# A change to a kernel

A Trainium2 kernel in raw Bass for eight cores. Each change is traced through the code before it is run; then its result is given, and at the end why.

## The inputs

From the reference program:

~~~python
kernel_name = 'mk_sandwich_d1_jaxref_1024_f1374e'
def setup_inputs(seed: int = 0):
    np.random.seed(seed)
    _w = jnp.asarray
    def _L0_attn_setup():
        import math
        import jax, jax.numpy as jnp
        import numpy as np
        D_MODEL = 1024
        N_HEADS = 16
        D_K = D_MODEL // N_HEADS
        EPS = 1e-06
        def _kernel_feats(data, P):
            norm = 1.0 / math.sqrt(math.sqrt(D_K))
            proj = jnp.einsum('bhnd,fd->bhnf', data * norm, P)
            return jax.nn.relu(proj) + 1e-06
        key = jax.random.key(seed)
        ks = jax.random.split(key, 10)
        B, N = (4, 8192)
        s = 1.0 / math.sqrt(D_MODEL)
        inp = {'x': jax.random.normal(ks[0], (B, N, D_MODEL), jnp.float32), 'Wq': jax.random.normal(ks[1], (D_MODEL, D_MODEL), jnp.float32) * s, 'bq': jnp.zeros((D_MODEL,), jnp.float32), 'Wk': jax.random.normal(ks[2], (D_MODEL, D_MODEL), jnp.float32) * s, 'bk': jnp.zeros((D_MODEL,), jnp.float32), 'Wv': jax.random.normal(ks[3], (D_MODEL, D_MODEL), jnp.float32) * s, 'bv': jnp.zeros((D_MODEL,), jnp.float32), 'Wo': jax.random.normal(ks[4], (D_MODEL, D_MODEL), jnp.float32) * s, 'bo': jnp.zeros((D_MODEL,), jnp.float32), 'P': jax.random.normal(ks[5], (D_K, D_K), jnp.float32)}
        return inp
    _L0_attn_in = _L0_attn_setup()
    def _L0_ffn_setup():
        import jax, jax.numpy as jnp
        import numpy as np
        MANT_BITS = 8
        _PWL_X = jnp.linspace(-4.0, 4.0, 33, dtype=jnp.float32)
        _PWL_Y = 0.5 * _PWL_X * (1.0 + jax.lax.erf(_PWL_X / jnp.sqrt(jnp.float32(2.0))))
        def float2fix(x, mantissa_bits):
            s = jnp.float32(2.0 ** mantissa_bits)
            q = jnp.round(x * s) / s
            return x + jax.lax.stop_gradient(q - x)
        def pwlin_gelu_basic(x, mantissa_bits_in, mantissa_bits_out):
            xq = float2fix(x, mantissa_bits_in)
            y = jnp.interp(xq, _PWL_X, _PWL_Y)
            y = jnp.where(xq > 4.0, xq, jnp.where(xq < -4.0, jnp.float32(0.0), y))
            return float2fix(y, mantissa_bits_out)
        key = jax.random.key(seed)
        k_x, k_w1, k_b1, k_w2, k_b2 = jax.random.split(key, 5)
        dim, ff_dim = (1024, 4096)
        B, S = (32, 512)
        sc1 = 1.0 / np.sqrt(dim)
        sc2 = 1.0 / np.sqrt(ff_dim)
        return {'x': jax.random.normal(k_x, (B, S, dim), dtype=jnp.float32), 'w1': jax.random.uniform(k_w1, (dim, ff_dim), jnp.float32, -sc1, sc1), 'b1': jax.random.uniform(k_b1, (ff_dim,), jnp.float32, -sc1, sc1), 'w2': jax.random.uniform(k_w2, (ff_dim, dim), jnp.float32, -sc2, sc2), 'b2': jax.random.uniform(k_b2, (dim,), jnp.float32, -sc2, sc2)}
    _L0_ffn_in = _L0_ffn_setup()
    _d = {
        "L0_attn_x": _L0_attn_in["x"],
        "L0_attn_Wq": _L0_attn_in["Wq"],
        "L0_attn_bq": _L0_attn_in["bq"],
        "L0_attn_Wk": _L0_attn_in["Wk"],
        "L0_attn_bk": _L0_attn_in["bk"],
        "L0_attn_Wv": _L0_attn_in["Wv"],
        "L0_attn_bv": _L0_attn_in["bv"],
        "L0_attn_Wo": _L0_attn_in["Wo"],
        "L0_attn_bo": _L0_attn_in["bo"],
        "L0_attn_P": _L0_attn_in["P"],
        "L0_ffn_w1": _L0_ffn_in["w1"],
        "L0_ffn_b1": _L0_ffn_in["b1"],
        "L0_ffn_w2": _L0_ffn_in["w2"],
        "L0_ffn_b2": _L0_ffn_in["b2"],
    }
    _x0 = _d["L0_attn_x"]
    _d["L0_attn_x"] = jax.random.normal(jax.random.fold_in(jax.random.key(seed), 1), (32, 2048, 1024), dtype=_x0.dtype)
    del _x0
    return _d
~~~

## The kernel

This version passes the check below. Parts that the changes do not touch are left out, as marked.

~~~python
import contextlib
import numpy as np
import ml_dtypes
import concourse.bass as bass
import concourse.mybir as mybir
from concourse.bass_utils import run_bass_kernel_spmd
F32 = mybir.dt.float32
BF16 = mybir.dt.bfloat16
I32 = mybir.dt.int32
AF = mybir.ActivationFunctionType
ALU = mybir.AluOpType
BFNP = ml_dtypes.bfloat16
B, N, D, H, DK, FF = 32, 2048, 1024, 16, 64, 4096
NCORES = 8
BCORE = B // NCORES
NT = BCORE * N // 128
NBLK = NT // 2
NQ = 8
LAG = 3
CNORM = float(DK ** -0.25)
EPS_LN = 1e-5
EPS_ATT = 1e-6
MAGIC = 49152.0
class Prog:
    ENGS = ("T", "V", "S", "G", "Y")
    def __init__(self, nc, es):
        self.nc, self.es = nc, es
        self.sem, self.count = {}, {}
        self.ops = {e: [] for e in self.ENGS}
        self.seen = {e: {} for e in self.ENGS}
        for e in ("T", "V", "S", "G"):
            self.semaphore(e)
    def semaphore(self, name):
        if name not in self.sem:
            self.sem[name] = self.es.enter_context(self.nc.semaphore("s_" + name))
            self.count[name] = 0
        return self.sem[name]
    def emit(self, eng, fn, waits, sig, step, own):
        sem = self.semaphore(sig) if sig else None
# ... lines 40 to 53 left out
        def run(h):
            for s, v in (todo[:-1] if own else todo):
                h.wait_ge(s, v)
            ins = fn(h)
            if own and todo:
                ins.wait_op(todo[-1][0], todo[-1][1], "sem-ge")
            if sem is not None:
                ins.then_inc(sem, step)
        self.ops[eng].append(run)
        return tok
    def V(self, fn, *waits, own=True):
        return self.emit("V", fn, waits, "V", 1, own)
    def S(self, fn, *waits, own=True):
        return self.emit("S", fn, waits, "S", 1, own)
    def G(self, fn, *waits):
        return self.emit("G", fn, waits, "G", 1, True)
    def T(self, fn, *waits, sig=False):
        return self.emit("T", fn, waits, "T" if sig else None, 1, False)
    def dma(self, eng, sig, out, in_, *waits):
        return self.emit(eng, lambda h: h.dma_start(out=out, in_=in_), waits, sig, 16, False)
    def done(self, eng, sig):
        n = self.count[sig]
        s = self.sem[sig]
        self.ops[eng].append(lambda h: h.wait_ge(s, n))
def build_program():
    nc = bass.Bass("TRN2", target_bir_lowering=False)
    def inp(name, shape, dt=F32):
        return nc.dram_tensor(name, shape, dt, kind="ExternalInput").ap()
# ... lines 82 to 87 left out
    w2_d = inp("w2_d", [FF, D])
    pbd_d = inp("pbd_d", [128, 128])
    bk_d = inp("bk_d", [128, 8])
    bq_d = inp("bq_d", [128, 8])
    bvb_d = inp("bvb_d", [128, D])
    b1_d = inp("b1_d", [128, 32])
    bo3_d = inp("bo3_d", [3, D])
    b23_d = inp("b23_d", [3, D])
    msk3_d = inp("msk3_d", [3, 2])
    sel_d = inp("sel_d", [48, D], BF16)
    idb_d = inp("idb_d", [128, 128], BF16)
    mskb_d = inp("mskb_d", [128, 128], BF16)
    msk16_d = inp("msk16_d", [128, 128], BF16)
    yout = nc.dram_tensor("yout", [BCORE, N, D], F32, kind="ExternalOutput").ap()
    qscr = nc.dram_tensor("qscr", [NBLK, 128, 8, 256], BF16).ap()
    mscr = nc.dram_tensor("mscr", [BCORE, 128, 8 * D], BF16).ap()
    w2scr = nc.dram_tensor("w2scr", [128, 32 * D], BF16).ap()
# ... lines 105 to 107 left out
    with es:
        p = Prog(nc, es)
        base = 16512
        KB = 1024
        def sb(name, kb, cols, dt):
            off = base + int(kb * KB)
            return nc.alloc_sbuf_tensor_at(name, [128, cols], dt, offset=off, align_bytes=32)[:]
# ... lines 115 to 138 left out
        mst = [sb(f"mst{i}", k, D, BF16) for i, k in enumerate((192.5, 194.5, 136, 138, 140, 142))]
        mskb = sb("mskb", 196.5, 128, BF16)
        msk16 = sb("msk16", 196.75, 128, BF16).rearrange("p (c j) -> p c j", j=16)
        pbf = sb("pbf", 197, 128, F32)
        pbb = sb("pbb", 197.5, 128, BF16)
        bqn = sb("bqn", 197.75, 8, F32)
        msk3 = sb("msk3", 197.875, 4, F32)
        bkn = sb("bkn", 198, 8, F32)
        bkx = sb("bkx", 184.25, D, F32)
        bo3 = sb("bo3", 188.5, D, F32)
        b23 = sb("b23", 192.5, D, F32)
        msb = sb("msb", 64, 8 * D, BF16)
        w2r = [sb(f"w2r{i}", k, 2 * D, BF16) for i, k in enumerate((80, 84, 88, 92, 190.5, 194.5))]
        y0b = [sb(f"y0b{i}", 96 + 4 * i, D, F32) for i in range(2)]
        y1b = [sb(f"y1b{i}", 104 + 4 * i, D, F32) for i in range(2)]
        rr = [sb(f"rr{i}", 112 + 4 * i, D, F32) for i in range(2)]
        kbuf = [sb(f"kbuf{i}", 120 + 4 * i, D, I32) for i in range(2)]
        jbi = [sb(f"jbi{i}", 148 + 4 * i, D, I32) for i in range(2)]
        jbf = [a.bitcast(F32) for a in jbi]
        segb = sb("segb", 172.25, D, I32)
        qf = [sb(f"qf{i}", k, 8 * 256, BF16).rearrange("p (c j) -> p c j", j=256)
              for i, k in enumerate((176.25, 164))]
# ... lines 161 to 164 left out
        hilo = sb("hilo", 147, 256, BF16)
        yb = [sb(f"yb{i}", k, D, BF16) for i, k in enumerate((184.25, 186.25, 188.5))]
        sel = sb("sel", 198.5, D, BF16)
        b2row = sb("b2row", 200.5, D, BF16)
        junk = sb("junk", 202.5, D, BF16)
        idb = sb("idb", 204.5, 128, BF16)
        one = sb("one", 204.75, 128, BF16)
# ... lines 172 to 174 left out
        rsA = sb("rsA", 206.5, NT, F32)
        st = sb("st", 206.75, 96, F32)
        b1s = sb("b1s", 207.125, 32, F32)
        chs = sb("chs", 207.25, 8, F32)
        cst = sb("cst", 207.3125, 8, F32)
        e3 = sb("e3", 207.375, 128, BF16)
        c_half, c_q, c_seg, c_mag = (cst[:, k:k + 1] for k in range(4))
        bk = [es.enter_context(nc.psum_tensor(f"bk{i}", [128, 512], F32)) for i in range(8)]
        bk = [b[:] for b in bk]
        psT = bk[4].bitcast(BF16)
        def chunks(ap, n=4):
            return ap.rearrange("p (c j) -> p c j", c=n)
        t_x = {}
        rows = lambda a: a.rearrange("(c p) d -> p c d", p=128)
        seg3 = lambda a, n: a.rearrange("p (c d) -> p c d", c=n)
        def load_w(name, k, dst, src, *w):
            return p.dma("Y", f"{name}{k}", seg3(dst, 8)[:, 2 * k:2 * k + 2, :],
                         rows(src)[:, 2 * k:2 * k + 2, :], *w)
        def cast_w(k, dst, src, t_src):
            a, b = (slice((2 * k + i) * D, (2 * k + i + 1) * D) for i in range(2))
            return [p.V(lambda v: v.tensor_copy(out=dst[:, a], in_=src[:, a]), t_src),
                    p.S(lambda s: s.copy(out=dst[:, b], in_=src[:, b]), t_src)]
        for out, src in ((pbf, pbd_d), (idb, idb_d), (bqn, bq_d), (bkn, bk_d)):
            t_c0 = p.dma("Y", "c0", out, src)
        t_x[0] = p.dma("Y", "x0", xr[0], xtile[0])
        t_wk = [load_w("lk", k, wkf, wk_n) for k in range(4)]
        t_x[1] = p.dma("Y", "x1", xr[1], xtile[1])
        t_wv = [load_w("lv", k, wvf, wv_t) for k in range(4)]
        for t in range(2, 4):
            t_x[t] = p.dma("Y", f"x{t}", xr[t], xtile[t])
        t_one = p.V(lambda v: v.memset(one, 1.0))
        t_z = p.V(lambda v: v.memset(e3, 0.0))
        t_z = p.V(lambda v: v.memset(e3[64:67], 1.0), t_z)
        t_z = p.V(lambda v: v.memset(b2row, 0.0))
        t_z = p.V(lambda v: v.memset(sel, 0.0))
        for col, val in ((c_half, -0.5), (c_q, 0.25), (c_seg, -31.5 / 64.0), (c_mag, MAGIC)):
            t_cst = p.V(lambda v, col=col, val=val: v.memset(col, val))
        for i in range(2):
# ... lines 213 to 219 left out
        def ln_stats(t):
            c = 12 * (t % 2)
            s6 = st[:, c:c + 12]
            a = p.V(lambda v: v.bn_stats(out=s6[:, 0:6], in_=xr[t % 4][:, 0:512]), t_x[t], t_mv.get(t - 2))
            b = p.V(lambda v: v.bn_stats(out=s6[:, 6:12], in_=xr[t % 4][:, 512:1024]))
            return b, s6
# ... lines 226 to 234 left out
        def ln_apply(t):
            t_xn[t] = p.V(lambda v: v.tensor_scalar(
                out=xn[t % 2], in0=xr[t % 4], scalar1=mv[:, 2 * t:2 * t + 1],
                scalar2=rsA[:, t:t + 1], op0=ALU.subtract, op1=ALU.mult),
                t_mv[t], t_rs[t], t_tp.get(t - 2))
        def load_x(t):
            t_x[t] = p.dma("Y", f"x{t % 4}", xr[t % 4], xtile[t], t_xn[t - 4])
        t_qmm = {}
        def ln_transpose(t, free):
            for c in range(8):
                tt = p.T(lambda e, c=c: e.transpose(psT[:, c * 128:c * 128 + 128],
                                                    in_=xn[t % 2][:, c * 128:c * 128 + 128],
                                                    identity=idb),
                         *((t_xn[t], free) if c == 0 else ()), sig=(c == 7))
            t_tp[t] = tt
        def ln_evac(t):
            q = (t % 4) * 128
            t_te[t] = p.V(lambda v: v.tensor_copy(out=xnT[(t // 4) % 2][:, :, q:q + 128],
                                                  in_=chunks(psT, 8)),
                          t_tp[t], t_qmm.get(t // 4 - 2))
        def ln_transpose_dma(t):
            q = (t % 4) * 128
            t_te[t] = p.emit("Y", lambda h: h.dma_start_transpose(
                out=xnT[(t // 4) % 2][:, :, q:q + 128], in_=xn[t % 2]),
                (t_xn[t], t_qmm.get(t // 4 - 2)), f"t{t % 2}", 16, False)
            t_tp[t] = t_te[t]
        t_fe = {}
        def fold(name, hf, src, dst, banks, t_src, ev):
            for d in range(8):
                n = hf * 8 + d
                i = banks[n % len(banks)]
                for c in range(4):
                    o = (hf * 4 + c) * D + d * 128
                    tt = p.T(lambda e, o=o, c=c, i=i: e.matmul(
                        bk[i][:, c * 128:c * 128 + 128], lhsT=src[:, o:o + 128], rhs=pbb,
                        start=(c == 0), stop=(c == 3)),
                        *((*t_src[4 * hf:4 * hf + 4], t_pbb, *t_free.get(i, ())) if c == 0 else ()),
                        sig=(c == 3))
                out = dst[:, d * D + hf * 512:d * D + hf * 512 + 512]
                if ev[n % len(ev)] == "S":
                    t_free[i] = [p.S(lambda s, out=out, i=i: s.copy(out=out, in_=bk[i]), tt)]
                else:
                    t_free[i] = [p.V(lambda v, out=out, i=i: v.tensor_copy(out=out, in_=bk[i]), tt)]
                t_fe[name] = [*t_fe.get(name, ())[-1:], *t_free[i]]
            return tt
# ... lines 280 to 288 left out
        for hf in range(2):
# ... lines 290 to 303 left out
        ln_apply(1)
        for t in range(4, 6):
            load_x(t)
        for out, src in ((msk3[64:67, 0:2], msk3_d), (bo3[64:67], bo3_d),
                         (b23[64:67], b23_d), (b1s, b1_d),
                         (mskb, mskb_d), (msk16, msk16_d.rearrange("p (c j) -> p c j", j=16))):
            t_c1 = p.dma("Y", "c1", out, src)
        t_sel = p.dma("Y", "c2", sel[0:48], sel_d, t_z)
        t_wq = [load_w("lq", k, wqf, wq_n, *t_wkc[2 * k:2 * k + 2]) for k in range(4)]
        def split3(src, out, t_row):
            a = src[64:67]
            h = junk[64:67]
            tt = None
            for k in range(2):
                tt = p.V(lambda v: v.tensor_copy(out=h, in_=a), tt, t_row)
                tt = p.V(lambda v, k=k: v.scalar_tensor_tensor(
                    out=a, in0=h, scalar=msk3[64:67, k:k + 1], in1=a, op0=ALU.mult, op1=ALU.add), tt)
            return p.V(lambda v: v.tensor_copy(out=out[64:67], in_=a), tt)
        def bias_rows():
            s1 = st[64:67, 90:91]
            b1 = p.V(lambda v: v.tensor_scalar(out=b1s, in0=b1s, scalar1=256.0, scalar2=None,
                                               op0=ALU.mult), t_c1)
            r = p.V(lambda v: v.reduce_sum(out=s1, in_=bo3[64:67], axis=mybir.AxisListType.X))
            r = p.V(lambda v: v.tensor_scalar(out=s1, in0=s1, scalar1=-1.0 / D, scalar2=None,
                                              op0=ALU.mult), r)
            r = p.V(lambda v: v.tensor_scalar(out=bo3[64:67], in0=bo3[64:67], scalar1=s1,
                                              scalar2=None, op0=ALU.add), r)
            r = split3(bo3, sel, r)
            return b1, split3(b23, b2row, r)
        t_ka, t_kf, t_ve, t_qe, t_kv, t_kve, t_qs = {}, {}, {}, {}, {}, {}, {}
        def k_proj(t):
            for hf in range(2):
                for d in range(8):
                    tt = p.T(lambda e, d=d, hf=hf: e.matmul(
                        bk[hf], lhsT=xnT[(t // 4) % 2][:, d, (t % 4) * 128:(t % 4) * 128 + 128],
                        rhs=wkp[:, d * D + hf * 512:d * D + hf * 512 + 512],
                        start=(d == 0), stop=(d == 7)),
                        *((t_te[t], *t_fe["k"], *t_free[hf]) if d == 0 else ()), sig=(d == 7))
                t_ka[(t, hf)] = p.V(lambda v, hf=hf: v.tensor_tensor(
                    out=kf[t % 2][:, hf * 512:hf * 512 + 512], in0=bk[hf],
                    in1=bkb[:, hf * 512:hf * 512 + 512], op=ALU.add),
                    tt, t_bkb, t_kv.get(t - 2))
                t_free[hf] = [t_ka[(t, hf)]]
        def k_floor(t):
            t_kf[t] = p.V(lambda v: v.tensor_scalar(out=kf[t % 2], in0=kf[t % 2], scalar1=EPS_ATT,
                                                    scalar2=None, op0=ALU.max), t_ka[(t, 1)])
# ... lines 350 to 372 left out
        def q_store(n):
            b, c = divmod(n, 8)
            t_qs[n] = p.dma("Y", f"q{n % 4}", qscr[2 * b:2 * b + 2, :, c, :].rearrange("b p j -> p b j"),
                            qst[n % 4].rearrange("p (b j) -> p b j", b=2), t_qe[n])
# ... lines 377 to 388 left out
        t_mk, t_ks, t_kt, t_ch, t_ms = {}, {}, {}, {}, {}
        def kv_out(s):
            t_kve[s] = []
            for i, n in enumerate((3, 3, 2)):
                t_kve[s].append(p.S(lambda e, i=i, n=n: e.copy(
                    out=kvs[:, 3 * i:3 * i + n, :],
                    in_=bk[5 + i][:, 0:129 * n].rearrange("p (c j) -> p c j", j=129)),
                    t_kv[16 * s + 15], t_mk.get(s - 1), t_row))
        def kv_mask(s):
            for c in range(8):
                tt = p.V(lambda v, c=c: v.scalar_tensor_tensor(
                    out=kvb[:, c, :], in0=bvb[:, c * 128:c * 128 + 128], scalar=kvs[:, c, 128:129],
                    in1=kvs[:, c, 0:128], op0=ALU.mult, op1=ALU.add),
                    *t_kve[s], t_kt.get(s - 1), t_c1, t_bvb)
            t_ks[s] = p.V(lambda v: v.tensor_tensor(
                out=ksz[s], in0=msk16, in1=kvs[:, :, 128:129].to_broadcast([128, 8, 16]),
                op=ALU.mult))
            t_mk[s] = p.V(lambda v: v.tensor_tensor(
                out=kvb, in0=kvb, in1=mskb.unsqueeze(1).to_broadcast([128, 8, 128]), op=ALU.mult), tt)
        def kv_transpose(s, free):
            for c in range(8):
                tt = p.T(lambda e, c=c: e.transpose(psT[:, c * 128:c * 128 + 128], in_=kvb[:, c, :],
                                                    identity=idb),
                         *((t_mk[s], free) if c == 0 else ()), sig=(c == 7))
            t_kt[s] = tt
            return p.V(lambda v: v.tensor_copy(out=kvT, in_=psT), tt, t_ms.get((s - 1, 7, "mm")))
        def k_const(s, free):
            for c in range(8):
                tt = p.T(lambda e, c=c: e.matmul(bk[4][0:16, 0:1], lhsT=ksz[s][:, c, :],
                                                 rhs=one[:, 0:1], start=(c == 0), stop=(c == 7)),
                         *((t_ks[s], free) if c == 0 else ()), sig=(c == 7))
            t_ch[s] = p.V(lambda v: v.tensor_scalar(
                out=chs[0:16, s:s + 1], in0=bk[4][0:16, 0:1], scalar1=EPS_ATT, scalar2=EPS_ATT,
                op0=ALU.mult, op1=ALU.add), tt)
            return t_ch[s]
# ... lines 424 to 451 left out
        FB = [bk[2], bk[3]]
        HB = [bk[6], bk[7]]
        ACC = [bk[0], bk[1], bk[4], bk[5]]
        f_free = [[], []]
        t_qf, t_x2l, t_m, t_hl, t_bc, t_qn, t_o = {}, {}, {}, {}, {}, {}, {}
        t_or, t_osq, t_x2, t_x2r, t_xa, t_xt, t_xe = {}, {}, {}, {}, {}, {}, {}
        t_w1mm, t_k, t_y0, t_y1, t_seg, t_j, t_d, t_p, t_z, t_y = ({} for _ in range(10))
        t_w2mm, t_w2l, t_acc, t_dr, t_fr, t_fi, t_add, t_st = ({} for _ in range(8))
        t_jk = {0: None}
        def load_q(J):
            w = t_o[(J - 2, 1)] if J >= 2 else (t_ka[(NT - 1, 1)], t_kv.get(NT - 1))[J]
            n = 8 * (J // 2)
            t_qf[J] = p.dma("Y", f"f{J % 2}", qf[J % 2], qscr[J], w, *(t_qs[n + c] for c in range(4, 8)))
        def load_x2(m, *t_w):
            w = t_add[m - 6] if m >= 6 else (t_xn[NT - 1] if m < 4 else t_qmm[15])
            t_x2l[m] = p.dma("Y", f"x{m % 6}", xr[m % 6], xtile[m], w, *t_w)
        def load_m(s, k):
            w = t_o[(8 * s - 1, 1)] if s else t_ka[(NT - 1, 1)]
            a = slice(2 * k * D, 2 * k * D + 2 * D)
            t_m.setdefault(s, []).append(p.dma("Y", f"msb{k}", msb[:, a], mscr[s][:, a], w,
                                               t_ms[(s, 2 * k, "st")], t_ms[(s, 2 * k + 1, "st")]))
        def load_w2(n, *w):
            o = (n % 16) * 2 * D
            t_w2l[n] = p.dma("Y", f"w{n % 6}", w2r[n % 6], w2scr[:, o:o + 2 * D], t_w2,
                             t_w2mm.get((n - 6) // 2), *w)
# ... lines 477 to 490 left out
        def fr_bc(J, k):
            f = (k + 1) % 2
            for i in range(2):
                c = 2 * k + i
                tt = p.T(lambda e, c=c, i=i: e.matmul(
                    FB[f][:, i * 256:i * 256 + 256], lhsT=sel[:, c * 128:c * 128 + 128],
                    rhs=hilo, start=(i == 0), stop=(i == 1)),
                    *((t_hl[J], t_sel, t_row, *f_free[f]) if i == 0 else ()), sig=(i == 1))
            t_bc[J] = tt
            t_bc[(J, k)] = tt
        def fr_qn(J, k):
            f = (k + 1) % 2
            a = qf[J % 2][:, 2 * k:2 * k + 2, :]
            t_qn[J] = p.V(lambda v: v.scalar_tensor_tensor(
                out=a, in0=a, scalar=EPS_ATT, in1=chunks(FB[f], 2), op0=ALU.add, op1=ALU.mult),
                t_bc[(J, k)])
            f_free[f] = [t_qn[J]]
        def fr_o(J, s2):
            for hf in range(2):
                b = FB[hf]
                p.T(lambda e, b=b, hf=hf: e.matmul(
                    b, lhsT=e3, rhs=sel[:, hf * 512:hf * 512 + 512],
                    start=True, stop=False), t_qn[J], *t_m[J // 8], t_row, t_sel, *f_free[hf])
                for c in range(8):
                    tt = p.T(lambda e, c=c, b=b, hf=hf: e.matmul(
                        b, lhsT=qf[J % 2][:, c, s2 * 128:s2 * 128 + 128],
                        rhs=msb[:, c * D + hf * 512:c * D + hf * 512 + 512],
                        start=False, stop=(c == 7)), sig=(c == 7))
                t_o[(J, s2, hf)] = tt
            t_o[(J, s2)] = tt
        def fr_sq(J, s2):
            o = 46 + 5 * s2
            col = lambda i: st[:, o + i:o + i + 1]
            for hf in range(2):
                a = p.S(lambda s, hf=hf: s.activation(out=junk[:, hf * 512:hf * 512 + 512], in_=FB[hf],
                                                      func=AF.Square, accum_out=col(hf)),
                        t_o[(J, s2, hf)], t_or.get((J - 1, s2)), t_jk[0], own=False)
            t_jk[0] = t_osq[(J, s2)] = a
            g = p.G(lambda g: g.tensor_tensor(out=col(2), in0=col(0), in1=col(1), op=ALU.add), a)
            g = p.G(lambda g: g.tensor_scalar(out=col(3), in0=col(2), scalar1=1.0 / D, scalar2=EPS_LN,
                                              op0=ALU.mult, op1=ALU.add), g)
            t_or[(J, s2)] = p.G(lambda g: g.tensor_tensor(out=col(4), in0=col(3), in1=c_half,
                                                          op=ALU.pow), g, t_x2.get((J - 1, s2)))
        def fr_x2(J, s2):
            m = 2 * J + s2
            r = st[:, 50 + 5 * s2:51 + 5 * s2]
            for hf in range(2):
                a = xr[m % 6][:, hf * 512:hf * 512 + 512]
                t = p.V(lambda v, a=a, hf=hf: v.scalar_tensor_tensor(
                    out=a, in0=FB[hf], scalar=r, in1=a, op0=ALU.mult, op1=ALU.add),
                    t_or[(J, s2)], t_x2l[m])
                f_free[hf] = [t]
            t_x2[(J, s2)] = t
# ... lines 544 to 558 left out
        def fr_xn(J, s2):
            m = 2 * J + s2
            mean, r = mv[:, 2 * m:2 * m + 1], st[:, 60 + 5 * s2:61 + 5 * s2]
            t_xa[(J, s2)] = p.V(lambda v: v.tensor_scalar(
                out=xn2, in0=xr[m % 6], scalar1=mean, scalar2=r, op0=ALU.subtract, op1=ALU.mult),
                t_x2r[(J, s2)], t_xt.get((J, 0) if s2 else (J - 1, 1)), t_tp[NT - 1])
        def fr_t(J, s2):
            b = FB[s2].bitcast(BF16)
            for c in range(8):
                tt = p.T(lambda e, c=c: e.transpose(b[:, c * 128:c * 128 + 128],
                                                    in_=xn2[:, c * 128:c * 128 + 128], identity=idb),
                         *((t_xa[(J, s2)], *f_free[s2]) if c == 0 else ()), sig=(c == 7))
            t_xt[(J, s2)] = tt
        def fr_te(J, s2):
            b = FB[s2].bitcast(BF16)
            t_xe[(J, s2)] = p.V(lambda v: v.tensor_copy(
                out=xnF[J % 2][:, :, s2 * 128:s2 * 128 + 128], in_=chunks(b, 8)),
                t_xt[(J, s2)], t_w1mm.get((8 * (J - 2) + 7, 1)), t_kv[NT - 1], t_mk[BCORE - 1])
            f_free[s2] = [t_xe[(J, s2)]]
        def fr_t_dma(J, s2):
            t_xt[(J, s2)] = t_xe[(J, s2)] = p.emit("Y", lambda h: h.dma_start_transpose(
                out=xnF[J % 2][:, :, s2 * 128:s2 * 128 + 128], in_=xn2),
                (t_xa[(J, s2)], t_w1mm.get((8 * (J - 2) + 7, 1)), t_kv[NT - 1], t_mk[BCORE - 1]),
                f"t{s2}", 16, False)
        def ff_w1(g, a):
            j, i = divmod(g, NQ)
            for sub in range(2):
                fc = 4 * i + 2 * a + sub
                for d in range(8):
                    tt = p.T(lambda e, d=d, fc=fc, sub=sub: e.matmul(
                        HB[a][:, sub * 256:sub * 256 + 256],
                        lhsT=w1[:, d * FF + fc * 128:d * FF + fc * 128 + 128], rhs=xnF[j % 2][:, d, :],
                        start=(sub == 0 and d == 0), stop=(sub == 1 and d == 7)),
                        *((t_xe[(j, 0)], t_xe[(j, 1)], t_w1, t_k.get((g - 1, a)), t_kve[BCORE - 1][2])
                          if sub == 0 and d == 0 else ()), sig=(sub == 1 and d == 7))
            t_w1mm[(g, a)] = tt
        def ff_k(g, a):
            i = g % NQ
            for sub in range(2):
                fc = 4 * i + 2 * a + sub
                o = a * 512 + sub * 256
                t_k[(g, a)] = p.S(lambda s, sub=sub, fc=fc, o=o: s.activation(
                    out=kbuf[g % 2][:, o:o + 256], in_=HB[a][:, sub * 256:sub * 256 + 256],
                    func=AF.Identity, scale=256.0, bias=b1s[:, fc:fc + 1]),
                    t_w1mm[(g, a)], t_j.get(g - 2), t_seg.get(g - 2), t_b1s, t_lastm)
        def ff_seg(g):
            t_seg[g] = p.S(lambda s: s.activation(out=segb, in_=kbuf[g % 2], func=AF.Identity,
                                                  scale=1.0 / 64.0, bias=c_seg),
                           t_k[(g, 1)], t_y1.get(g - 1), *t_lastq)
        def ff_y01(g):
            t_y0[g] = p.S(lambda s: s.activation(out=y0b[g % 2], in_=segb, func=AF.Gelu, scale=0.25),
                          t_seg[g], t_z.get(g - 2), t_qmm[15])
            t_y1[g] = p.S(lambda s: s.activation(out=y1b[g % 2], in_=segb, func=AF.Gelu, scale=0.25,
                                                 bias=c_q), t_p.get(g - 2))
        def ff_j(g):
            t_j[g] = p.V(lambda v: v.tensor_scalar(out=jbi[g % 2], in0=kbuf[g % 2], scalar1=63,
                                                   scalar2=None, op0=ALU.bitwise_and),
                         t_k[(g, 1)], t_y.get(g - 2), t_qmm[15])
        def ff_d(g):
            t_d[g] = p.V(lambda v: v.tensor_tensor(out=y1b[g % 2], in0=y1b[g % 2], in1=y0b[g % 2],
                                                   op=ALU.subtract), t_y1[g])
        def ff_p(g):
            t_p[g] = p.V(lambda v: v.tensor_tensor(out=jbf[g % 2], in0=jbi[g % 2], in1=y1b[g % 2],
                                                   op=ALU.mult), t_d[g], t_j[g])
        def ff_z(g):
            t_z[g] = p.V(lambda v: v.scalar_tensor_tensor(out=jbf[g % 2], in0=jbf[g % 2],
                                                          scalar=1.0 / 64.0, in1=y0b[g % 2],
                                                          op0=ALU.mult, op1=ALU.add), t_p[g])
        def ff_y(g):
            t_y[g] = p.V(lambda v: v.tensor_scalar(out=yb[g % 3], in0=jbf[g % 2], scalar1=MAGIC,
                                                   scalar2=MAGIC, op0=ALU.add, op1=ALU.subtract),
                         t_z[g], t_w2mm.get(g - 3), t_kt[BCORE - 1])
        def ff_w2(q):
            j, i = divmod(q, NQ)
            for n in range(4):
                s2, hf = divmod(n, 2)
                if i == 0:
                    p.T(lambda e, n=n, hf=hf: e.matmul(
                        ACC[n], lhsT=e3, rhs=b2row[:, hf * 512:hf * 512 + 512],
                        start=True, stop=False), t_dr.get((j - 1, n)), *t_acc0)
                for f in range(4):
                    pr = 2 * q + f // 2
                    tt = p.T(lambda e, f=f, pr=pr, n=n, s2=s2, hf=hf: e.matmul(
                        ACC[n], lhsT=yb[q % 3][:, f * 256 + s2 * 128:f * 256 + s2 * 128 + 128],
                        rhs=w2r[pr % 6][:, (f % 2) * D + hf * 512:(f % 2) * D + hf * 512 + 512],
                        start=False, stop=(i == 7 and f == 3)),
                        t_y[q], t_w2l[pr], sig=(f == 3 and (n == 3 or i == 7)))
                t_acc[(q, n)] = tt
            t_w2mm[q] = tt
        def fi_drain(j, n):
            s2, hf = divmod(n, 2)
            o = 28 + 9 * s2
            t_dr[(j, n)] = p.V(lambda v: v.scalar_tensor_tensor(
                out=rr[s2][:, hf * 512:hf * 512 + 512], in0=ACC[n], scalar=MAGIC,
                in1=c_mag.to_broadcast([128, 512]), op0=ALU.add, op1=ALU.subtract,
                accum_out=st[:, o + hf:o + hf + 1]),
                t_acc[(8 * j + 7, n)], t_st.get((j - 1, s2)), t_fr.get((j - 1, s2)), own=False)
# ... lines 656 to 672 left out
        def fi_norm(j, s2):
            o = 28 + 9 * s2
            t_fi[(j, s2)] = p.S(lambda s: s.activation(
                out=rr[s2], in_=rr[s2], func=AF.Identity, scale=st[:, o + 7:o + 8],
                bias=st[:, o + 8:o + 9]), t_fr[(j, s2)])
        def fi_add(j, s2):
            m = 2 * j + s2
            t_add[m] = p.V(lambda v: v.tensor_tensor(out=rr[s2], in0=rr[s2], in1=xr[m % 6], op=ALU.add),
                           t_fi[(j, s2)])
        def fi_store(j, s2):
            m = 2 * j + s2
            t_st[(j, s2)] = p.dma("Y", f"o{s2}", ytile[m], rr[s2], t_add[m])
        t_wof = {}
        for t in range(NT):
# ... lines 687 to 709 left out
                k_proj(t)
                k_floor(t)
            if t == NT - 1:
                load_q(0)
                for k in range(4):
                    load_m(0, k)
            v_proj(t)
            if t == 3:
                t_wqc = [x for k in range(4) for x in cast_w(k, stq, wqf, t_wq[k])]
                for hf in range(2):
                    t_fq = fold("q", hf, stq, wqp, (0, 1, 2, 3), t_wqc, "VS")
            if t == 6:
                t_b1s, t_row = bias_rows()
            if t == 3:
                t_bvb = p.dma("Y", "c4", bvb, bvb_d)
            if 4 <= t < 8:
                t_wof[t - 4] = load_w("wo", t - 4, stwo, wo_t, *t_wvc)
# ... lines 727 to 768 left out
        def last_q(c):
            q_proj(NT // 4 - 1, c)
            q_store(n + c)
# ... lines 772 to 787 left out
            fr_bc(0, k)
            fr_qn(0, k)
        last_q(5)
        fr_o(0, 0)
        fr_sq(0, 0)
        kv_mask(s)
        last_q(6)
        fr_x2(0, 0)
        fr_sq2(0, 0)
        last_q(7)
        t_kte[s] = kv_transpose(s, t_ch[s - 1])
        k_const(s, t_kte[s])
        fr_o(0, 1)
        fr_sq(0, 1)
        fr_x2(0, 1)
        fr_sq2(0, 1)
        fr_xn(0, 0)
# ... lines 805 to 814 left out
        fr_te(0, 1)
        t_mend = [t_ms[(s, c, "st")] for c in range(2, 8)]
        t_lastm = t_ms[(s, 7, "mm")]
        t_lastq = [t_qs[8 * 16 - 4 + i] for i in range(4)]
        t_acc0 = [*t_free[0], *t_free[1], *t_free[4], *t_free[5]]
        for n in range(4, 6):
            load_w2(n, t_lastm, *t_mend, t_mk[s], t_qe[127])
        load_q(1)
        load_x2(2, *t_mend)
        load_x2(3, *t_mend)
        for g in range(NBLK * NQ + LAG):
            j, i = divmod(g, NQ)
            J = j + 1
            front = J < NBLK
            last = j - 1 if j >= 1 else None
            if front and i == 7 and J + 1 < NBLK:
                load_x2(2 * J + 2)
                load_x2(2 * J + 3)
            if g < NBLK * NQ:
                ff_w1(g, 0)
                ff_w1(g, 1)
            if 1 <= g <= NBLK * NQ:
                ff_y01(g - 1)
            if g < NBLK * NQ:
                ff_k(g, 0)
            if last is not None and i == 3:
                fi_stat(last, 0)
            if last is not None and i == 4:
                fi_stat(last, 1)
            if front and i == 5:
                fr_sq(J, 1)
            if last is not None and i == 5:
                fi_norm(last, 1)
            if g < NBLK * NQ:
                ff_k(g, 1)
                ff_seg(g)
            if front and i == 1:
                fr_bc(J, 0)
                fr_bc(J, 1)
            if front and i == 3:
                fr_o(J, 0)
            if 1 <= g <= NBLK * NQ:
                ff_d(g - 1)
            if 2 <= g <= NBLK * NQ + 1:
                ff_y(g - 2)
            if 1 <= g <= NBLK * NQ:
                ff_p(g - 1)
            if front and i == 1:
                fr_qn(J, 0)
                fr_qn(J, 1)
            if front and i == 4:
                fr_x2(J, 0)
            if front and i == 5:
                fr_xn(J, 0)
                fr_t_dma(J, 0)
                fr_x2(J, 1)
            if front and i == 6:
                fr_xn(J, 1)
# ... lines 873 to 876 left out
            if last is not None and i == 6:
                fi_add(last, 1)
                fi_store(last, 1)
            if 1 <= g <= NBLK * NQ:
                ff_z(g - 1)
            if g < NBLK * NQ:
                ff_j(g)
            if front and i == 0:
                fr_den(J)
            if i >= 5 and (J + 1) % 8 == 0 and J + 1 < NBLK:
                load_m((J + 1) // 8, i - 5)
            if i == 0 and J % 8 == 0 and J < NBLK:
# ... lines 889 to 913 left out
        for s2 in range(2):
# ... lines 915 to 922 left out
        def _(h):
            for f in p.ops["T"]:
                f(h)
        @block.vector
        def _(h):
            for f in p.ops["V"]:
                f(h)
        @block.scalar
        def _(h):
            for f in p.ops["S"]:
                f(h)
        @block.gpsimd
        def _(h):
            for f in p.ops["G"]:
                f(h)
        @block.sync
        def _(h):
            for f in p.ops["Y"]:
                f(h)
    return nc
def _host_inputs(inputs):
    f32 = np.float32
    asc = np.ascontiguousarray
    get = lambda n: np.asarray(inputs[n], f32)
    P_ = get("L0_attn_P")
# ... lines 948 to 950 left out
    sel = np.zeros((48, D), f32)
# ... lines 952 to 954 left out
    mskb = np.zeros((128, 128), f32)
    mskb[0:64, 0:64] = 1.0
    mskb[64:128, 64:128] = 1.0
    msk16 = np.zeros((128, 8, 16), f32)
# ... lines 959 to 962 left out
    common = {
# ... lines 964 to 968 left out
        "bq_d": col(get("L0_attn_bq"), 8),
        "bvb_d": asc(np.broadcast_to(get("L0_attn_bv").reshape(1, D), (128, D))),
        "b1_d": col(get("L0_ffn_b1"), 32),
        "bo3_d": asc(np.broadcast_to(get("L0_attn_bo").reshape(1, D), (3, D))),
        "b23_d": asc(np.broadcast_to(get("L0_ffn_b2").reshape(1, D), (3, D))),
        "msk3_d": np.array([[0, 0], [-1, 0], [-1, -1]], f32),
        "sel_d": sel.astype(BFNP),
        "idb_d": np.eye(128, dtype=f32).astype(BFNP),
        "mskb_d": mskb.astype(BFNP),
        "msk16_d": msk16.reshape(128, 128).astype(BFNP),
    }
    x = asc(get("L0_attn_x"))
    return [dict(common, xin=x[i * BCORE:(i + 1) * BCORE]) for i in range(NCORES)]
def kernel(**inputs):
    in_maps = _host_inputs(inputs)
    nc = build_program()
    res = run_bass_kernel_spmd(nc, in_maps, core_ids=list(range(NCORES)))
    return np.concatenate([np.asarray(r["yout"]) for r in res.results], axis=0)
~~~

## The check

Each version is built for the chip and then run in the instruction-level simulator with its race detector on. The run must end, and the outputs must be finite and agree with the reference within bounds. A version can fail by a data race, a semaphore race, a deadlock, NaN or inf, wrong values, a read of memory that it has not written, or a refusal by the build. The simulator fills memory that was never written with NaN and refuses most reads of bytes that still belong to an earlier tile. The race detector takes semaphore waits and drains, with what follows from them, as order. Queue order serves between TensorE's matmuls and transposes, except in the row-tile case below; on another engine it does not order a compute instruction's write after an earlier compute instruction's read, whatever the distance. It also counts as data races, when nothing orders them, two engines on one PSUM bank and 32-partition quadrant, reads included; two matmuls from different row tiles of one tiling mode into one bank and quadrant; and two Pool instructions in which different Q7 cores both read or both write the same 16 partitions, the cores being counted from each operand's start partition. A wait on an engine's compute instruction covers its earlier compute instructions. Most reads of SBUF or PSUM bytes last written under another tensor's name are refused, padding included.

## Change 1, to the kernel above

~~~diff
--- before.py
+++ after.py
@@ -91,9 +91,8 @@
     bq_d = inp("bq_d", [128, 8])
     bvb_d = inp("bvb_d", [128, D])
     b1_d = inp("b1_d", [128, 32])
-    bo3_d = inp("bo3_d", [3, D])
-    b23_d = inp("b23_d", [3, D])
-    msk3_d = inp("msk3_d", [3, 2])
+    bo_d = inp("bo_d", [1, D])
+    b2_d = inp("b2_d", [1, D])
     sel_d = inp("sel_d", [48, D], BF16)
     idb_d = inp("idb_d", [128, 128], BF16)
     mskb_d = inp("mskb_d", [128, 128], BF16)
@@ -142,19 +141,16 @@
         pbf = sb("pbf", 197, 128, F32)
         pbb = sb("pbb", 197.5, 128, BF16)
         bqn = sb("bqn", 197.75, 8, F32)
-        msk3 = sb("msk3", 197.875, 4, F32)
         bkn = sb("bkn", 198, 8, F32)
         bkx = sb("bkx", 184.25, D, F32)
-        bo3 = sb("bo3", 188.5, D, F32)
-        b23 = sb("b23", 192.5, D, F32)
         msb = sb("msb", 64, 8 * D, BF16)
         w2r = [sb(f"w2r{i}", k, 2 * D, BF16) for i, k in enumerate((80, 84, 88, 92, 190.5, 194.5))]
         y0b = [sb(f"y0b{i}", 96 + 4 * i, D, F32) for i in range(2)]
-        y1b = [sb(f"y1b{i}", 104 + 4 * i, D, F32) for i in range(2)]
+        y1b = sb("y1b", 104, D, F32)
         rr = [sb(f"rr{i}", 112 + 4 * i, D, F32) for i in range(2)]
         kbuf = [sb(f"kbuf{i}", 120 + 4 * i, D, I32) for i in range(2)]
-        jbi = [sb(f"jbi{i}", 148 + 4 * i, D, I32) for i in range(2)]
-        jbf = [a.bitcast(F32) for a in jbi]
+        jbi = sb("jbi", 148, D, I32)
+        jbf = jbi.bitcast(F32)
         segb = sb("segb", 172.25, D, I32)
         qf = [sb(f"qf{i}", k, 8 * 256, BF16).rearrange("p (c j) -> p c j", j=256)
               for i, k in enumerate((176.25, 164))]
@@ -165,7 +161,8 @@
         hilo = sb("hilo", 147, 256, BF16)
         yb = [sb(f"yb{i}", k, D, BF16) for i, k in enumerate((184.25, 186.25, 188.5))]
         sel = sb("sel", 198.5, D, BF16)
-        b2row = sb("b2row", 200.5, D, BF16)
+        bot = sb("bot", 152, D, F32)
+        b2t = sb("b2t", 108, D, F32)
         junk = sb("junk", 202.5, D, BF16)
         idb = sb("idb", 204.5, 128, BF16)
         one = sb("one", 204.75, 128, BF16)
@@ -177,7 +174,6 @@
         b1s = sb("b1s", 207.125, 32, F32)
         chs = sb("chs", 207.25, 8, F32)
         cst = sb("cst", 207.3125, 8, F32)
-        e3 = sb("e3", 207.375, 128, BF16)
         c_half, c_q, c_seg, c_mag = (cst[:, k:k + 1] for k in range(4))
         bk = [es.enter_context(nc.psum_tensor(f"bk{i}", [128, 512], F32)) for i in range(8)]
         bk = [b[:] for b in bk]
@@ -203,9 +199,6 @@
         for t in range(2, 4):
             t_x[t] = p.dma("Y", f"x{t}", xr[t], xtile[t])
         t_one = p.V(lambda v: v.memset(one, 1.0))
-        t_z = p.V(lambda v: v.memset(e3, 0.0))
-        t_z = p.V(lambda v: v.memset(e3[64:67], 1.0), t_z)
-        t_z = p.V(lambda v: v.memset(b2row, 0.0))
         t_z = p.V(lambda v: v.memset(sel, 0.0))
         for col, val in ((c_half, -0.5), (c_q, 0.25), (c_seg, -31.5 / 64.0), (c_mag, MAGIC)):
             t_cst = p.V(lambda v, col=col, val=val: v.memset(col, val))
@@ -304,32 +297,17 @@
         ln_apply(1)
         for t in range(4, 6):
             load_x(t)
-        for out, src in ((msk3[64:67, 0:2], msk3_d), (bo3[64:67], bo3_d),
-                         (b23[64:67], b23_d), (b1s, b1_d),
-                         (mskb, mskb_d), (msk16, msk16_d.rearrange("p (c j) -> p c j", j=16))):
+        for out, src in ((b1s, b1_d), (mskb, mskb_d), (msk16, msk16_d.rearrange("p (c j) -> p c j", j=16))):
             t_c1 = p.dma("Y", "c1", out, src)
         t_sel = p.dma("Y", "c2", sel[0:48], sel_d, t_z)
         t_wq = [load_w("lq", k, wqf, wq_n, *t_wkc[2 * k:2 * k + 2]) for k in range(4)]
-        def split3(src, out, t_row):
-            a = src[64:67]
-            h = junk[64:67]
-            tt = None
-            for k in range(2):
-                tt = p.V(lambda v: v.tensor_copy(out=h, in_=a), tt, t_row)
-                tt = p.V(lambda v, k=k: v.scalar_tensor_tensor(
-                    out=a, in0=h, scalar=msk3[64:67, k:k + 1], in1=a, op0=ALU.mult, op1=ALU.add), tt)
-            return p.V(lambda v: v.tensor_copy(out=out[64:67], in_=a), tt)
-        def bias_rows():
-            s1 = st[64:67, 90:91]
-            b1 = p.V(lambda v: v.tensor_scalar(out=b1s, in0=b1s, scalar1=256.0, scalar2=None,
-                                               op0=ALU.mult), t_c1)
-            r = p.V(lambda v: v.reduce_sum(out=s1, in_=bo3[64:67], axis=mybir.AxisListType.X))
-            r = p.V(lambda v: v.tensor_scalar(out=s1, in0=s1, scalar1=-1.0 / D, scalar2=None,
+        def centre_bo(t_in):
+            m = st[:, 90:91]
+            r = p.V(lambda v: v.reduce_sum(out=m, in_=bot, axis=mybir.AxisListType.X), t_in)
+            r = p.V(lambda v: v.tensor_scalar(out=m, in0=m, scalar1=-1.0 / D, scalar2=None,
                                               op0=ALU.mult), r)
-            r = p.V(lambda v: v.tensor_scalar(out=bo3[64:67], in0=bo3[64:67], scalar1=s1,
-                                              scalar2=None, op0=ALU.add), r)
-            r = split3(bo3, sel, r)
-            return b1, split3(b23, b2row, r)
+            return p.V(lambda v: v.tensor_scalar(out=bot, in0=bot, scalar1=m, scalar2=None,
+                                                 op0=ALU.add), r)
         t_ka, t_kf, t_ve, t_qe, t_kv, t_kve, t_qs = {}, {}, {}, {}, {}, {}, {}
         def k_proj(t):
             for hf in range(2):
@@ -393,7 +371,7 @@
                 t_kve[s].append(p.S(lambda e, i=i, n=n: e.copy(
                     out=kvs[:, 3 * i:3 * i + n, :],
                     in_=bk[5 + i][:, 0:129 * n].rearrange("p (c j) -> p c j", j=129)),
-                    t_kv[16 * s + 15], t_mk.get(s - 1), t_row))
+                    t_kv[16 * s + 15], t_mk.get(s - 1), t_bkb))
         def kv_mask(s):
             for c in range(8):
                 tt = p.V(lambda v, c=c: v.scalar_tensor_tensor(
@@ -456,7 +434,7 @@
         t_qf, t_x2l, t_m, t_hl, t_bc, t_qn, t_o = {}, {}, {}, {}, {}, {}, {}
         t_or, t_osq, t_x2, t_x2r, t_xa, t_xt, t_xe = {}, {}, {}, {}, {}, {}, {}
         t_w1mm, t_k, t_y0, t_y1, t_seg, t_j, t_d, t_p, t_z, t_y = ({} for _ in range(10))
-        t_w2mm, t_w2l, t_acc, t_dr, t_fr, t_fi, t_add, t_st = ({} for _ in range(8))
+        t_w2mm, t_w2l, t_acc, t_dr, t_fr, t_fi, t_add, t_st, t_sd = ({} for _ in range(9))
         t_jk = {0: None}
         def load_q(J):
             w = t_o[(J - 2, 1)] if J >= 2 else (t_ka[(NT - 1, 1)], t_kv.get(NT - 1))[J]
@@ -495,7 +473,7 @@
                 tt = p.T(lambda e, c=c, i=i: e.matmul(
                     FB[f][:, i * 256:i * 256 + 256], lhsT=sel[:, c * 128:c * 128 + 128],
                     rhs=hilo, start=(i == 0), stop=(i == 1)),
-                    *((t_hl[J], t_sel, t_row, *f_free[f]) if i == 0 else ()), sig=(i == 1))
+                    *((t_hl[J], t_sel, *f_free[f]) if i == 0 else ()), sig=(i == 1))
             t_bc[J] = tt
             t_bc[(J, k)] = tt
         def fr_qn(J, k):
@@ -505,17 +483,23 @@
                 out=a, in0=a, scalar=EPS_ATT, in1=chunks(FB[f], 2), op0=ALU.add, op1=ALU.mult),
                 t_bc[(J, k)])
             f_free[f] = [t_qn[J]]
+        def o_seed(J, s2):
+            for hf in range(2):
+                f_free[hf] = [p.S(lambda s, hf=hf: s.copy(out=FB[hf], in_=bot[:, hf * 512:hf * 512 + 512]),
+                                  t_bo, *f_free[hf], own=False)]
+        def acc_seed(j, n):
+            hf = n % 2
+            t_sd[(j, n)] = p.S(lambda s: s.copy(out=ACC[n], in_=b2t[:, hf * 512:hf * 512 + 512]),
+                               t_b2, t_dr.get((j - 1, n)), *t_acc0, own=False)
         def fr_o(J, s2):
             for hf in range(2):
                 b = FB[hf]
-                p.T(lambda e, b=b, hf=hf: e.matmul(
-                    b, lhsT=e3, rhs=sel[:, hf * 512:hf * 512 + 512],
-                    start=True, stop=False), t_qn[J], *t_m[J // 8], t_row, t_sel, *f_free[hf])
                 for c in range(8):
                     tt = p.T(lambda e, c=c, b=b, hf=hf: e.matmul(
                         b, lhsT=qf[J % 2][:, c, s2 * 128:s2 * 128 + 128],
                         rhs=msb[:, c * D + hf * 512:c * D + hf * 512 + 512],
-                        start=False, stop=(c == 7)), sig=(c == 7))
+                        start=False, stop=(c == 7), skip_group_check=True),
+                        *((t_qn[J], *t_m[J // 8], *f_free[hf]) if c == 0 else ()), sig=(c == 7))
                 t_o[(J, s2, hf)] = tt
             t_o[(J, s2)] = tt
         def fr_sq(J, s2):
@@ -608,41 +592,37 @@
         def ff_y01(g):
             t_y0[g] = p.S(lambda s: s.activation(out=y0b[g % 2], in_=segb, func=AF.Gelu, scale=0.25),
                           t_seg[g], t_z.get(g - 2), t_qmm[15])
-            t_y1[g] = p.S(lambda s: s.activation(out=y1b[g % 2], in_=segb, func=AF.Gelu, scale=0.25,
-                                                 bias=c_q), t_p.get(g - 2))
+            t_y1[g] = p.S(lambda s: s.activation(out=y1b, in_=segb, func=AF.Gelu, scale=0.25,
+                                                 bias=c_q), t_p.get(g - 1))
         def ff_j(g):
-            t_j[g] = p.V(lambda v: v.tensor_scalar(out=jbi[g % 2], in0=kbuf[g % 2], scalar1=63,
+            t_j[g] = p.V(lambda v: v.tensor_scalar(out=jbi, in0=kbuf[g % 2], scalar1=63,
                                                    scalar2=None, op0=ALU.bitwise_and),
-                         t_k[(g, 1)], t_y.get(g - 2), t_qmm[15])
+                         t_k[(g, 1)], t_y.get(g - 1), t_qmm[15])
         def ff_d(g):
-            t_d[g] = p.V(lambda v: v.tensor_tensor(out=y1b[g % 2], in0=y1b[g % 2], in1=y0b[g % 2],
+            t_d[g] = p.V(lambda v: v.tensor_tensor(out=y1b, in0=y1b, in1=y0b[g % 2],
                                                    op=ALU.subtract), t_y1[g])
         def ff_p(g):
-            t_p[g] = p.V(lambda v: v.tensor_tensor(out=jbf[g % 2], in0=jbi[g % 2], in1=y1b[g % 2],
+            t_p[g] = p.V(lambda v: v.tensor_tensor(out=jbf, in0=jbi, in1=y1b,
                                                    op=ALU.mult), t_d[g], t_j[g])
         def ff_z(g):
-            t_z[g] = p.V(lambda v: v.scalar_tensor_tensor(out=jbf[g % 2], in0=jbf[g % 2],
+            t_z[g] = p.V(lambda v: v.scalar_tensor_tensor(out=jbf, in0=jbf,
                                                           scalar=1.0 / 64.0, in1=y0b[g % 2],
                                                           op0=ALU.mult, op1=ALU.add), t_p[g])
         def ff_y(g):
-            t_y[g] = p.V(lambda v: v.tensor_scalar(out=yb[g % 3], in0=jbf[g % 2], scalar1=MAGIC,
+            t_y[g] = p.V(lambda v: v.tensor_scalar(out=yb[g % 3], in0=jbf, scalar1=MAGIC,
                                                    scalar2=MAGIC, op0=ALU.add, op1=ALU.subtract),
                          t_z[g], t_w2mm.get(g - 3), t_kt[BCORE - 1])
         def ff_w2(q):
             j, i = divmod(q, NQ)
             for n in range(4):
                 s2, hf = divmod(n, 2)
-                if i == 0:
-                    p.T(lambda e, n=n, hf=hf: e.matmul(
-                        ACC[n], lhsT=e3, rhs=b2row[:, hf * 512:hf * 512 + 512],
-                        start=True, stop=False), t_dr.get((j - 1, n)), *t_acc0)
                 for f in range(4):
                     pr = 2 * q + f // 2
                     tt = p.T(lambda e, f=f, pr=pr, n=n, s2=s2, hf=hf: e.matmul(
                         ACC[n], lhsT=yb[q % 3][:, f * 256 + s2 * 128:f * 256 + s2 * 128 + 128],
                         rhs=w2r[pr % 6][:, (f % 2) * D + hf * 512:(f % 2) * D + hf * 512 + 512],
-                        start=False, stop=(i == 7 and f == 3)),
-                        t_y[q], t_w2l[pr], sig=(f == 3 and (n == 3 or i == 7)))
+                        start=False, stop=(i == 7 and f == 3), skip_group_check=True),
+                        t_y[q], t_w2l[pr], t_sd[(j, n)], sig=(f == 3 and (n == 3 or i == 7)))
                 t_acc[(q, n)] = tt
             t_w2mm[q] = tt
         def fi_drain(j, n):
@@ -710,6 +690,7 @@
                 k_proj(t)
                 k_floor(t)
             if t == NT - 1:
+                t_bo = centre_bo(p.dma("Y", "c4", bot, bo_d.to_broadcast([128, D]), t_qmm[14]))
                 load_q(0)
                 for k in range(4):
                     load_m(0, k)
@@ -719,7 +700,8 @@
                 for hf in range(2):
                     t_fq = fold("q", hf, stq, wqp, (0, 1, 2, 3), t_wqc, "VS")
             if t == 6:
-                t_b1s, t_row = bias_rows()
+                t_b1s = p.V(lambda v: v.tensor_scalar(out=b1s, in0=b1s, scalar1=256.0, scalar2=None,
+                                                      op0=ALU.mult), t_c1)
             if t == 3:
                 t_bvb = p.dma("Y", "c4", bvb, bvb_d)
             if 4 <= t < 8:
@@ -788,6 +770,7 @@
             fr_bc(0, k)
             fr_qn(0, k)
         last_q(5)
+        o_seed(0, 0)
         fr_o(0, 0)
         fr_sq(0, 0)
         kv_mask(s)
@@ -797,6 +780,7 @@
         last_q(7)
         t_kte[s] = kv_transpose(s, t_ch[s - 1])
         k_const(s, t_kte[s])
+        o_seed(0, 1)
         fr_o(0, 1)
         fr_sq(0, 1)
         fr_x2(0, 1)
@@ -817,6 +801,9 @@
         t_lastm = t_ms[(s, 7, "mm")]
         t_lastq = [t_qs[8 * 16 - 4 + i] for i in range(4)]
         t_acc0 = [*t_free[0], *t_free[1], *t_free[4], *t_free[5]]
+        t_b2 = p.dma("Y", "c3", b2t, b2_d.to_broadcast([128, D]), t_qmm[15])
+        for n in range(4):
+            acc_seed(0, n)
         for n in range(4, 6):
             load_w2(n, t_lastm, *t_mend, t_mk[s], t_qe[127])
         load_q(1)
@@ -835,6 +822,9 @@
                 ff_w1(g, 1)
             if 1 <= g <= NBLK * NQ:
                 ff_y01(g - 1)
+            if i == 3 and 1 <= j < NBLK:
+                for n in range(4):
+                    acc_seed(j, n)
             if g < NBLK * NQ:
                 ff_k(g, 0)
             if last is not None and i == 3:
@@ -847,23 +837,26 @@
                 fi_norm(last, 1)
             if g < NBLK * NQ:
                 ff_k(g, 1)
+            if front and i == 4:
+                o_seed(J, 1)
+            if g < NBLK * NQ:
                 ff_seg(g)
+            if front and i == 2:
+                o_seed(J, 0)
             if front and i == 1:
                 fr_bc(J, 0)
                 fr_bc(J, 1)
             if front and i == 3:
                 fr_o(J, 0)
+            if front and i == 4:
+                fr_x2(J, 0)
             if 1 <= g <= NBLK * NQ:
                 ff_d(g - 1)
-            if 2 <= g <= NBLK * NQ + 1:
-                ff_y(g - 2)
             if 1 <= g <= NBLK * NQ:
                 ff_p(g - 1)
             if front and i == 1:
                 fr_qn(J, 0)
                 fr_qn(J, 1)
-            if front and i == 4:
-                fr_x2(J, 0)
             if front and i == 5:
                 fr_xn(J, 0)
                 fr_t_dma(J, 0)
@@ -879,6 +872,7 @@
                 fi_store(last, 1)
             if 1 <= g <= NBLK * NQ:
                 ff_z(g - 1)
+                ff_y(g - 1)
             if g < NBLK * NQ:
                 ff_j(g)
             if front and i == 0:
@@ -969,9 +963,8 @@
         "bq_d": col(get("L0_attn_bq"), 8),
         "bvb_d": asc(np.broadcast_to(get("L0_attn_bv").reshape(1, D), (128, D))),
         "b1_d": col(get("L0_ffn_b1"), 32),
-        "bo3_d": asc(np.broadcast_to(get("L0_attn_bo").reshape(1, D), (3, D))),
-        "b23_d": asc(np.broadcast_to(get("L0_ffn_b2").reshape(1, D), (3, D))),
-        "msk3_d": np.array([[0, 0], [-1, 0], [-1, -1]], f32),
+        "bo_d": asc(get("L0_attn_bo").reshape(1, D)),
+        "b2_d": asc(get("L0_ffn_b2").reshape(1, D)),
         "sel_d": sel.astype(BFNP),
         "idb_d": np.eye(128, dtype=f32).astype(BFNP),
         "mskb_d": mskb.astype(BFNP),
~~~

### Trace

1. Hunks in order.
 - Inputs: `bo3_d`, `b23_d`, `msk3_d` go; `bo_d`, `b2_d` [1, D] come.
 - SBUF: `msk3`, `bo3`, `b23`, `b2row`, `e3` go. `y1b` becomes one buffer at 104 KiB and `jbi` one at 148. `bot` is at 152, `b2t` at 108, 4 KiB each.
 - Memsets of `e3` and `b2row` go; the `c1` loads shrink.
 - `bias_rows` becomes `centre_bo`, using `st[:, 90:91]`.
 - `kv_out` waits on `t_bkb` instead of `t_row`; `fr_bc` drops `t_row`.
 - New `o_seed` (S copy of `bot` into `FB`, i.e. bk2 and bk3) and `acc_seed` (S copy of `b2t` into `ACC`, i.e. bk0, 1, 4, 5). `fr_o` and `ff_w2` lose the e3 matmul and run with `start=False`.
 - `ff_*` use the single `y1b` and `jbi`.
 - `t_bo` is made at t = NT-1. `t_b1s` is made at t = 6. `o_seed(0, 0)` and `o_seed(0, 1)` join the last phase, with `t_b2` and four `acc_seed(0, n)`.
 - Loop: `acc_seed(j, n)` at i = 3, `o_seed(J, 1)` at i = 4, `o_seed(J, 0)` at i = 2; `fr_x2(J, 0)` moves up; `ff_y(g - 1)` follows `ff_z(g - 1)`.
 - Host: matching arrays.

2. Space. `bot` takes the bytes 152-156 that `jbi1` had and `b2t` the bytes 108-112 that `y1b1` had. The rest only shrinks, so no sum is needed.

3. Is `b2t` loaded before it is read? `t_b2 = p.dma("Y", "c3", b2t, ...)` waits `t_qmm[15]`, the same token that `ff_y01` uses before it overwrites this region, and `acc_seed` waits `t_b2`. `bot` is loaded after `t_qmm[14]`, centred on V with each op waiting on the one before, and `o_seed` waits `t_bo`. Earlier tenants of 152 lie in unprinted declarations, so that part stays open.

4. Semaphore `c4` is used twice: `bvb` brings it to 16, `bot` to 32. Can the second DMA meet `kv_mask`'s wait for 16 early? The `bot` DMA is emitted at t = NT-1 = 63 behind `t_qmm[14]`, far after the first load, and the later wait is for 32. No fault is seen.

5. Single `jbi` and `y1b`, trip g = 5. V order: `ff_d(4)`, `ff_p(4)`, `ff_z(4)`, `ff_y(4)`, `ff_j(5)`. `ff_j(5)` waits `t_y.get(4)`, emitted just before it. `ff_y01(4)`, writing `y1b` on S, waits `t_p.get(3)`, emitted at g = 4. `ff_p(4)` waits `t_j[4]` and `t_d[4]`. `segb` is rewritten by `ff_seg(5)` after `t_y1.get(4)`. At g = 0 the tokens are None. At g = 256, the last with these ops, `ff_y(255)` is emitted and `ff_j` is not. `yb[g % 3]` for `ff_y(4)` waits `t_w2mm.get(1)`. With LAG = 3 that belongs to g = 4, provided the unprinted call is `ff_w2(g - LAG)`. These orders hold on the printed lines.

6. Do seeds in `FB` survive the first `start=False` matmul? The Trainium skill's PSUM page says ScalarE writes leave `has_written` alone, and a matmul without first_mm adds only where the bit is set. `fr_bc` runs start on columns 0-255, then start=False on 256-511, over 128 partitions, so every bit of the bank ends set. `fr_o` then adds onto the seed. For bk4 and bk5 the last writer before `acc_seed(0, n)` is `m_chunk` or another unprinted part; undecided.

7. First block. `o_seed(0, 0)` takes `f_free` from `fr_qn(0, k)` and sets `f_free[hf]` to its own S token, which `fr_o(0, 0)` waits on. `fr_x2(0, 0)` then sets `f_free[hf] = [t]`, a V token. `o_seed(0, 1)` comes after it in the code, so it waits for that V read. `fr_o(0, 1)` waits for the seed. This pair is ordered.

8. Block J = 1 in the loop (g = 0 to 7). At i = 2, `o_seed(1, 0)` writes bk2 and bk3 and leaves `f_free` = its S tokens. At i = 3, `fr_o(1, 0)` waits on those and accumulates; it does not touch `f_free`. At g = 4 the code order is `ff_k(4, 1)`, `o_seed(1, 1)`, `ff_seg(4)`, then `fr_x2(1, 0)`. What does `o_seed(1, 1)` wait on? `t_bo, *f_free[hf]`, and `f_free[hf]` is still the S token of `o_seed(1, 0)`. The V read of bk2 and bk3 in `fr_x2(1, 0)` (`in0=FB[hf]`) has not been emitted, so its token cannot be among the waits.

9. Does anything else order the two? Reader side: `fr_x2(1, 0)` waits `t_or[(1, 0)]` and `t_x2l[2]`. `t_or` comes from G after `fr_sq(1, 0)`, which must precede and says nothing of `o_seed(1, 1)`. Writer side: S ops ahead of the seed, such as `ff_k(4, 1)`, wait `t_w1mm[(4, 1)]` and `t_j.get(2)`, V work from trip 2, before `fr_x2(1, 0)` in V's stream. Waits on V cover no later V instructions. So the S write of bk2/bk3 and the V read of the same 128 partitions and the same bytes are unordered. It is also a bank and quadrant conflict between ScalarE and VectorE.

10. Could the race be harmless because the reader always comes first? No. `fr_x2(1, 0)` needs a G chain of three ops after `fr_sq(1, 0)`, while the seed needs only S to reach it. If the seed wins, `fr_x2` adds `bot` times r instead of the attention row. Could an unprinted line alter `f_free` between i = 2 and i = 4? A token that would help is that of `fr_x2(1, 0)` or one that follows from it, and its printed call comes later.

11. Consequence for `fr_o(J, 1)`: after `fr_x2(J, 0)` sets `f_free[hf]` to V tokens, the seed's S token is lost. If `fr_o(1, 1)` is emitted after that, in unprinted lines, its TensorE writes do not wait for `o_seed(1, 1)` either, a second possible race.

12. `acc_seed(j, n)` at g = 8j + 3 waits `t_dr.get((j - 1, n))`. The last `ff_w2` of block j-1 is q = 8j - 1, at g = 8j + 2, so a drain emitted then has its token; the drain call itself is unprinted. `ff_w2` waits `t_sd[(j, n)]`. No fault is seen.

13. Weighing. The first block is ordered, and the ff chain too. The seed of the second half in each looped block is issued before the read of the first half is even emitted, from g = 4 on, and no wait connects them. It holds on every schedule as a missing order, so a race detector should report it before any comparison of values. The open points (bits in bk4/bk5, place of the later `fr_bc`) would show later as values. The forecast is a data race on bk2/bk3 between `o_seed(1, 1)` and `fr_x2(1, 0)`.

Verdict before the run: it fails with a data race (chance of passing: 4 in 100).

### Result

The version failed with a data race.

~~~text
PsumBankConflict: PSUM bank conflict (core 0): Activation WRITE(bk2) and the earlier PE WRITE(bk2) both use PSUM bank 2, partitions 0-31, and nothing orders them: the earlier instruction is PE instruction #4204 and engine Activation is only synchronized with PE instructions through #4185.
Prior Instruction I-4846 :  PE Matmult out=[dt.float32@bk2_set:[[512, 128], [1, 512]]] in=[dt.bfloat16@msb_90_set+2048:[[8192, 128], [1, 512]], dt.bfloat16@qf1_107_set+640:[[2048, 128], [1, 128]]] start_tensor_calc=False stop_tensor_calc=False tile_size=(128, 128) tile_position=(0, 0) 
Current Instruction I-23916 : ACT TensorCopy out=[dt.float32@bk2_set:[[512, 128], [1, 512]]] in=[dt.float32@bot_117_set:[[1024, 128], [1, 512]]]  update:S[s_S]++1
~~~

## Trying a fix

Step 11 found it, from step 8's order. Offsets 2048 and 640 give c = 2, hf = 0, s2 = 1: `fr_o(1, 1)`, PE #4204, beyond #4185, against `o_seed(1, 1)` on bk2. Seeds must follow the last reader's token. Whether the `i == 2` seed precedes left-out `fr_bc` calls too is open on the printed lines.

~~~diff
--- before.py
+++ after.py
@@ -838,17 +838,14 @@
             if g < NBLK * NQ:
                 ff_k(g, 1)
-            if front and i == 4:
-                o_seed(J, 1)
-            if g < NBLK * NQ:
                 ff_seg(g)
-            if front and i == 2:
-                o_seed(J, 0)
             if front and i == 1:
                 fr_bc(J, 0)
                 fr_bc(J, 1)
             if front and i == 3:
+                o_seed(J, 0)
                 fr_o(J, 0)
             if front and i == 4:
                 fr_x2(J, 0)
+                o_seed(J, 1)
             if 1 <= g <= NBLK * NQ:
                 ff_d(g - 1)
~~~

`o_seed(J, 1)` now takes the V tokens of `fr_x2(J, 0)`, and `fr_o(J, 1)` then finds the seed's token. `o_seed(J, 0)` stands directly before its matmuls, behind every `fr_qn`. Neither wait points at later work, so no deadlock is expected. The risks left are the written-bits of bk4 and bk5 in block 0 and whether all four drains are emitted before `acc_seed` at `i == 3`. Passing is somewhat more likely than not. Chance of passing: 64 in 100.

The patched version passed the check.

The run confirms that the patched version, not run on a chip, has no race left that the check reports. The patch cures the fault: each looped `o_seed(J, 1)` follows `fr_x2(J, 0)`. Moving `o_seed(J, 0)` to `i == 3` rests on a guess at left-out `fr_bc` calls, and no run tested it alone. It gives up an early seed; the other seed now stands behind `ff_seg`. No further place needs mending.

## Why change 1 failed

The check allows no unordered accesses by two engines to one PSUM bank and quadrant. Before the change no seed existed, and the `start=True` matmul waited on the V token. The Trainium skill's PSUM page describes such a pair as a hardware collision with mostly dropped writes. Even without overlap in time, a late copy would overwrite partial sums, so a chip could give wrong values (not run).

The trace in hindsight. The forecast of a data race was right. Step 8 found the misplaced call, and step 11 derived the reported pair, though it depended on the left-out position of `fr_o(1, 1)`.

Step 13 named another pair, `o_seed(1, 1)` against `fr_x2(1, 0)`. That race is real in the code, but no message shows it. Step 8 says that `f_free[hf]` still holds the S token of `o_seed(1, 0)`, which rests on left-out lines: a later `fr_qn` there would have replaced it with its own V token. That token too comes before `fr_x2(1, 0)`, so the race stands either way.

The patched version has neither race. Its pass also settles, in the simulator, the doubts of steps 3, 6 and 12 about earlier tenants of 152, the bits in bk4 and bk5 as far as the bounds show, and the drain call. The input `bo` is all zeros, so the pass does not test the values of the `bot` seeds.

To carry over. When a new writer of a PSUM bank joins a chain kept in one "last user" variable such as `f_free`, check that each call is emitted in the intended order of access, since a later-emitted older reader both escapes the writer's wait and erases its token for the next user.
